# A change to a kernel

A Trainium2 kernel in raw Bass. Each change is traced through the code before it is run; then its result is given, and at the end why.

## The inputs

From the reference program:

~~~python
kernel_name = 'mk_dlrm_tower_d1_rec_r8_0ae9fb'
~~~

The reference program's inputs, by name, type and shape:

~~~text
dense_ctx: float32 [1024, 16]
ids: int32 [1024, 39]
tbl_0: float32 [12500, 16]
tbl_1: float32 [12500, 16]
tbl_2: float32 [1000, 16]
tbl_3: float32 [1000, 16]
tbl_4: float32 [12500, 16]
tbl_5: float32 [1250, 16]
tbl_6: float32 [125000, 16]
tbl_7: float32 [1250, 16]
tbl_8: float32 [1250, 16]
tbl_9: float32 [12500, 16]
tbl_10: float32 [1250, 16]
tbl_11: float32 [125000, 16]
tbl_12: float32 [125000, 16]
tbl_13: float32 [1000, 16]
tbl_14: float32 [12500, 16]
tbl_15: float32 [1250, 16]
tbl_16: float32 [1000, 16]
tbl_17: float32 [12500, 16]
tbl_18: float32 [1000, 16]
tbl_19: float32 [1250, 16]
tbl_20: float32 [12500, 16]
tbl_21: float32 [125000, 16]
tbl_22: float32 [1000, 16]
tbl_23: float32 [1000, 16]
tbl_24: float32 [125000, 16]
tbl_25: float32 [1250, 16]
tbl_26: float32 [125000, 16]
tbl_27: float32 [125000, 16]
tbl_28: float32 [1000, 16]
tbl_29: float32 [12500, 16]
tbl_30: float32 [12500, 16]
tbl_31: float32 [12500, 16]
tbl_32: float32 [1000, 16]
tbl_33: float32 [125000, 16]
tbl_34: float32 [12500, 16]
tbl_35: float32 [1000, 16]
tbl_36: float32 [12500, 16]
tbl_37: float32 [12500, 16]
tbl_38: float32 [12500, 16]
W_top1: float32 [400, 512]
b_top1: float32 [512]
W_top2: float32 [512, 256]
b_top2: float32 [256]
W_top3: float32 [256, 1]
L0_rec_W0: float32 [128, 1521]
L0_rec_b0: float32 [128]
L0_rec_W1: float32 [128, 4992]
L0_rec_b1: float32 [128]
L0_rec_W2: float32 [128, 4992]
L0_rec_b2: float32 [128]
~~~

## The kernel

This version passes the check below. Parts that the changes do not touch are left out, as marked.

~~~python
import concourse.bass as bass
from concourse import mybir
from contextlib import ExitStack
FIELDS, D, H = 39, 16, 128
P = 128
TABLES = FIELDS
def build_tower(nc, dense_ctx, ids, tables, W_top1, b_top1, W_top2, b_top2, W_top3, W0, b0, W1, b1, W2, b2, out):
    f32, f32r, i32 = mybir.dt.float32, mybir.dt.float32r, mybir.dt.int32
    ALU = mybir.AluOpType
    ACT = mybir.ActivationFunctionType
    AX = mybir.AxisListType
    BATCH = ids.shape[0]
    CHUNKS = BATCH // P
    COLS = D * P
    HALF = COLS // 2
    SHIFTS = FIELDS // 2 + 1
    WRAPPED = FIELDS + SHIFTS - 1
    TURNED = max(WRAPPED, P // 2 + 1)
    PER_TILE = P // FIELDS
    PAIR_TILES = -(-SHIFTS // PER_TILE)
    SHIFTS_OF = [min(PER_TILE, SHIFTS - PER_TILE * t) for t in range(PAIR_TILES)]
    ROWS_OF = [n * FIELDS for n in SHIFTS_OF]
    FIRST_SLOTS = 4
    BANK = 512
    GROUP = BANK // H
    GROUPS = -(-FIELDS // GROUP)
    TILES = 2 * PAIR_TILES
# ... lines 28 to 38 stand in the diff
                  for d in range(D)]
    DVE_BEFORE = [[sum(WIDTH[:g]) - ACT_BEFORE[d][g] for g in range(GROUPS + 1)] for d in range(D)]
    TERMS = [ACT_BEFORE[d][GROUPS] + 2 for d in range(D)]
# ... lines 42 to 49 left out
    def summed(c, d, fields):
        if d < 0:
            c, d = c - 1, d + D
# ... lines 53 to 59 stand in the diff
    Y_SLICE, Y_AT = 5, 7
    COPY_SLICE, CUR_FROM, MOVE_SLICE = 2, 4, 5
    X0T_SLICES = (6, 7)
    G_FIRST = 8
# ... lines 64 to 75 left out
    L0_AT = [(1, 2) if d == D - 1 else (3, 5) for d in range(D)]
    X1_HI_AT = {1: (6, 7), 0: (15, 4)}
    X1_LO_AT = {1: (7, 1), 0: (15, 6)}
# ... lines 79 to 91 stand in the diff
    with ctx:
        def sb(name, shape, dt=f32):
            return ctx.enter_context(nc.sbuf_tensor(name, shape, dt))
        def sem(name):
            return ctx.enter_context(nc.semaphore(name))
        w1_hi = sb("w1_hi", [P, FIELDS * H], f32r)
        w1_lo = sb("w1_lo", [P, FIELDS * H], f32r)
# ... lines 99 to 105 stand in the diff
        btop2 = sb("btop2", [P, M2 // P])
        b0_col = sb("b0_col", [P, 1])
        b2_col = sb("b2_col", [P, 1])
# ... lines 109 to 111 left out
        ident = sb("ident", [P, P])
        own = sb("own", [P, SAMPLES_PER_G])
        ids_sb = sb("ids_sb", [P, CHUNKS, FIELDS], i32)
        idx = sb("idx", [P, FIELDS], i32)
# ... lines 116 to 123 stand in the diff
        pairs_lo = sb("pairs_lo", [PER_TILE * FIELDS, 2, HALF], f32r)
        x1_hi = sb("x1_hi", [P, COLS], f32r)
        x1_lo = sb("x1_lo", [P, COLS], f32r)
# ... lines 127 to 141 stand in the diff
        w0_raw = x2_r[:, :, :].rearrange("p g h -> p (g h)")[:, 0:FIELDS * FIELDS]
        more_pairs = x2_r[:, :, :].rearrange("p (s g) h -> p s (g h)", s=2)[0:PER_TILE * FIELDS, :, :]
        v_raw = x2_s[:, :, :].rearrange("p d h -> p (d h)")[:, 0:SHIFTS * FIELDS]
        ring = ctx.enter_context(nc.psum_tensor("ring", [P, RING, BANK], f32))
        l0_ps = ctx.enter_context(nc.psum_tensor("l0_ps", [P, HALF], f32))
        side = ctx.enter_context(nc.psum_tensor("side", [P, 2, BANK], f32))
# ... lines 148 to 154 left out
                    loads(chunk, s) + SLOT_BEFORE[i] + 16 * SHIFTS_OF[TILE[i][1]])
        def loads(chunk, s):
# ... lines 157 to 163 stand in the diff
            sem("consts_made"), sem("zeroed"), sem("own_made"), sem("e_cleared"))
        bias_sums, v_made = sem("bias_sums"), sem("v_made")
# ... lines 166 to 172 stand in the diff
        x1_hi_ready, x1_lo_ready, z0_summed, z0_ready = (
            sem("x1_hi_ready"), sem("x1_lo_ready"), sem("z0_summed"), sem("z0_ready"))
        y_group, act_group, dve_unit = sem("y_group"), sem("act_group"), sem("dve_unit")
        x2_done = sem("x2_done")
# ... lines 177 to 183 stand in the diff
        block = ctx.enter_context(nc.Block())
        def twos(ap):
# ... lines 186 to 191 stand in the diff
        def steps(eng, step):
            step(-1, 1, layer1=False, following=True, previous=False, mlp=False, gathers=True)
            step(0, 0, layer1=True, following=True, previous=False, mlp=False, gathers=True)
            step(1, 1, layer1=True, following=True, previous=True, mlp=False, gathers=True)
            with eng.Fori(2, CHUNKS - 3, 2) as c:
                step(c, 0, layer1=True, following=True, previous=True, mlp=True, gathers=True)
                step(c + 1, 1, layer1=True, following=True, previous=True, mlp=True, gathers=True)
            step(CHUNKS - 2, 0, layer1=True, following=True, previous=True, mlp=True, gathers=False)
            step(CHUNKS - 1, 1, layer1=True, following=False, previous=True, mlp=True, gathers=False)
            step(CHUNKS, 0, layer1=False, following=False, previous=True, mlp=True, gathers=False)
            step(CHUNKS + 1, 1, layer1=False, following=False, previous=False, mlp=True, gathers=False)
        def halves(c, layer1, following):
            return [(1, c)] * layer1 + [(0, c + 1)] * following
# ... lines 205 to 208 left out
        def _(sp):
            sp.dma_start(ids_sb[:, :, :], ids.rearrange("(c p) f -> p c f", p=P)).then_inc(ids_in, 16)
            sp.dma_start(w0_raw, W0).then_inc(w0_in, 16)
            sp.dma_start(w12_raw, W1).then_inc(w1_in, 16)
            col = lambda a: a.rearrange("(p o) -> p o", o=1)
# ... lines 214 to 221 stand in the diff
                sp.dma_start(btop1[:, :], b_top1.rearrange("(t p) -> p t", p=P)).then_inc(top_in, 16)
                sp.dma_start(btop2[:, :], b_top2.rearrange("(t p) -> p t", p=P)).then_inc(top_in, 16)
            sp.wait_ge(setup_ps, SETUP - SETUP_W2)
            sp.dma_start(w12_raw, W2).then_inc(w2_in, 16)
            def step(c, odd, layer1, following, previous, mlp, gathers):
                def pair_tile(chunk, i):
# ... lines 228 to 234 left out
                    for n in range(SHIFTS_OF[t]):
                        s = PER_TILE * t + n
                        sp.dma_start(products[n * FIELDS:(n + 1) * FIELDS, :],
                                     x0_t[s:s + FIELDS, half * HALF:(half + 1) * HALF]).then_inc(loaded, 16)
                def rep(chunk, half):
                    after(sp, x0t_ready, 4 * chunk + 2 * half + 2)
                    after(sp, pair_made, PAIR_TILES * (2 * chunk + half))
                    for n in range(PER_TILE):
                        sp.dma_start(x0_rep[n * FIELDS:(n + 1) * FIELDS, :],
                                     x0_t[0:FIELDS, half * HALF:(half + 1) * HALF]).then_inc(rep_in, 16)
                def x2_write(chunk, q):
                    n = D // QUARTERS
# ... lines 247 to 272 stand in the diff
                    if layer1:
                        rep(c + 1, 0)
# ... lines 275 to 280 left out
                    rep(c + 1, 1)
                    pair_tile(c + 1, PAIR_TILES)
                if layer1 and not following:
                    for q in range(QUARTERS - 1):
                        x2_write(c, q)
            steps(sp, step)
            for c0, c1 in ((0, CHUNKS - 1), (CHUNKS - 1, CHUNKS)):
                sp.wait_ge(y_ready, c1)
                with nc.allow_non_contiguous_dma(reason="a thousand words off the partitions"):
# ... lines 290 to 296 stand in the diff
                nc.gpsimd.indirect_dma_start(
                    e_in[:, f, :], None, tables[f], bass.IndirectOffsetOnAxis(ap=idx[:, f:f + 1], axis=0)
                ).then_inc(gathered, 16)
            pool.wait_ge(ids_in, 16)
            nc.gpsimd.tensor_copy(idx[:, :], ids_sb[:, 0, :]).then_inc(idx_ready, 1)
            nc.gpsimd.memset(ident[:, :], 0.0).then_inc(zeroed, 1)
# ... lines 303 to 309 stand in the diff
            def step(c, odd, layer1, following, previous, mlp, gathers):
                def next_index():
# ... lines 312 to 315 left out
                def multiply_pairs(chunk, i):
                    half, t = TILE[i]
                    n = TILES * chunk + i
                    rows = ROWS_OF[t]
# ... lines 320 to 324 left out
                    nc.gpsimd.tensor_tensor(products[0:rows, :], x0_rep[0:rows, :], products[0:rows, :],
                                            ALU.mult).then_inc(pair_made, 1)
                def lower_pairs(chunk, i):
                    n = TILES * chunk + i
                    rows = ROWS_OF[TILE[i][1]]
                    if isinstance(chunk, int) and chunk == 0 and i == PAIR_TILES + 1:
                        pool.wait_ge(pair_lo, n)
                    after(pool, pair_hi, n + 1)
                    after(pool, pair_used, n - 1)
# ... lines 334 to 357 stand in the diff
                    if gathers and d == INDEX_SLICE - 1:
                        next_index()
                    if gathers and d >= INDEX_SLICE:
# ... lines 361 to 366 left out
        def _(act):
            def setup_copy(batch, dst, rows, width):
                act.wait_ge(setup_ps, batch + 1)
                nc.scalar.activation(dst, ring[0:rows, batch % RING, 0:width], ACT.Copy).then_inc(setup_hi, 1)
            batch = 0
            for q in range(SETUP_V):
                act.wait_ge(setup_ps, batch + 1)
                for i, t in enumerate(range(4 * q, min(4 * q + 4, PAIR_TILES))):
                    rows = ROWS_OF[t]
                    last = nc.scalar.activation(v_hi[0:rows, t, :], ring[0:rows, batch % RING, i * H:(i + 1) * H],
                                                ACT.Copy)
                last.then_inc(setup_hi, 1)
# ... lines 379 to 384 left out
            def step(c, odd, layer1, following, previous, mlp, gathers):
# ... lines 386 to 390 left out
                def move_x0(d):
                    if following and d == MOVE_SLICE:
# ... lines 393 to 395 left out
                        if layer1:
                            act.wait_ge(dve_unit, summed(c, CUR_FROM, 0))
                        nc.scalar.activation(e_mid[:, 0:FIELDS, :], e_in[:, :, :], ACT.Copy)
                        nc.scalar.activation(e_mid[:, FIELDS:WRAPPED, :], e_in[:, 0:WRAPPED - FIELDS, :],
# ... lines 400 to 406 stand in the diff
                        chunk, i = made
                        n = TILES * chunk + i
                        rows = ROWS_OF[TILE[i][1]]
                        after(act, pair_made, n + 1)
                        after(act, pair_used, n - 1)
# ... lines 412 to 423 stand in the diff
                    if following and e in X0T_SLICES:
                        for q in range(2 * X0T_SLICES.index(e), 2 * X0T_SLICES.index(e) + 2):
                            after(act, x0t_ps, 4 * (c + 1) + q + 1)
                            for s in range(2):
# ... lines 428 to 447 stand in the diff
                                             bias=b2_sum[:, 0:1]).then_inc(z2_ready, 1)
                    if mlp and e == DENSE_SLICE:
                        after(act, dense_ps, c - 1)
                        nc.scalar.activation(dense_t, side[0:DENSE, 1, 0:P], ACT.Copy).then_inc(dense_ready, 1)
                    if mlp and e == H1_SLICE:
                        after(act, h1_ps, c - 1)
                        for m in range(M1 // P):
                            last = nc.scalar.activation(h1_sb[:, m, :], side[:, 1, m * P:(m + 1) * P], ACT.Relu,
                                                        bias=btop1[:, m:m + 1])
                        last.then_inc(h1_ready, 1)
                    if mlp and e == H2_SLICE:
                        after(act, h2_ps, c - 1)
                        for m in range(M2 // P):
                            last = nc.scalar.activation(h2_sb[:, m, :], side[:, 0, m * P:(m + 1) * P], ACT.Relu,
                                                        bias=btop2[:, m:m + 1])
                        last.then_inc(h2_ready, 1)
                    if mlp and e == Y_SLICE:
                        after(act, y_ps, c - 1)
                        nc.scalar.activation(y_sb[:, bass.ds(c - 2, 1)], side[:, 1, 0:1], ACT.Copy).then_inc(y_ready, 1)
                for d in range(D):
                    if not layer1:
                        move_x0(d)
                        side_work(d)
                        if following and d == X0T_SLICES[0] + 1:
                            act.wait_ge(x0t_ready, 2)
                            for n in range(PER_TILE):
                                act.dma_start(x0_rep[n * FIELDS:(n + 1) * FIELDS, :],
                                              x0_t[0:FIELDS, 0:HALF]).then_inc(rep_in, 16)
# ... lines 476 to 480 left out
                    n = D * c + d
                    if d == 0:
# ... lines 483 to 489 stand in the diff
                            side_work(d)
                        for half, chunk in halves(c, layer1, following):
# ... lines 492 to 500 left out
                        for i in range(WIDTH[g]):
                            j = GROUP * g + i
# ... lines 503 to 509 stand in the diff
            act.wait_ge(top_in, 96)
            steps(act, step)
        @block.vector
        def _(dve):
            dve.wait_ge(w0_in, 16)
            nc.vector.tensor_copy(v_raw[:, 0:FIELDS], w0_raw[:, 0:FIELDS * FIELDS:FIELDS + 1])
            for s in range(1, SHIFTS):
                for i0, i1, a, b in ((0, FIELDS - s, s, FIELDS * s),
# ... lines 518 to 522 left out
                    last = nc.vector.tensor_tensor(
# ... lines 524 to 526 left out
            last.then_inc(v_made, 1)
            dve.wait_ge(small_in, 48)
# ... lines 529 to 540 stand in the diff
                    dve.wait_ge(setup_hi, t // 4 + 1)
                last = nc.vector.tensor_tensor(v_lo[0:rows, t, :], ring[0:rows, t // 4, t % 4 * H:(t % 4 + 1) * H],
                                               v_hi[0:rows, t, :].bitcast(f32), ALU.subtract)
                if t % 4 == 3 or t == PAIR_TILES - 1:
                    last.then_inc(setup_lo, 1)
# ... lines 546 to 552 left out
            def step(c, odd, layer1, following, previous, mlp, gathers):
# ... lines 554 to 569 left out
                def first_pairs(d, g):
                    made = tile_made(c, d, layer1, following)
                    made_at, lo_at = (8, 9) if d == D - 1 else (MADE_MID, LO_MID)
                    if made and g in (made_at, lo_at):
# ... lines 574 to 576 left out
                        rows = ROWS_OF[t]
                        products, loaded, count = pair_slot(chunk, i)
                        if g == made_at:
                            after(dve, rep_in, 16 * PER_TILE * (2 * chunk + half + 1))
                            after(dve, loaded, count)
                            nc.vector.tensor_tensor(products[0:rows, :], x0_rep[0:rows, :], products[0:rows, :],
                                                    ALU.mult).then_inc(pair_made, 1)
# ... lines 584 to 589 left out
                def sum_terms(e, part):
                    d = e % D
                    if part == 0:
                        after(dve, act_group, scaled(c, e, GROUPS - 1))
                        after(dve, dve_unit, summed(c, e, DVE_BEFORE[d][GROUPS]))
                        if d % (D // QUARTERS) == 0:
                            q = d // (D // QUARTERS)
                            chunk = c if e >= 0 else c - 1
                            after(dve, x2_out[q % 2], 32 * chunk + 16 * (q // 2))
                    h = slice(SUM_WIDTH * part, SUM_WIDTH * (part + 1))
                    a = slice(h.start // 2, h.stop // 2)
                    last = nc.vector.tensor_reduce(
                        twos(x2_s[:, d % X2_SLOTS, h]),
                        terms[:, d % 2, a, 0:TERMS[d], :].rearrange("p a t b -> p a b t"), AX.X, ALU.add)
                    if part == SUM_PARTS - 1:
                        last.then_inc(x2_done, 1)
                def side_work(d, g):
                    for half, chunk in halves(c, layer1, following):
                        if (d, g) == X1_LO_AT[half]:
                            x1_lower(chunk, half)
                        if (d, g) == Z0_AT[half]:
                            z0_half(chunk, half, odd)
                    if not layer1:
# ... lines 613 to 619 stand in the diff
                        dve.wait_ge(e_cur_ready, c + 1)
# ... lines 621 to 623 left out
                    for g in range(GROUPS):
# ... lines 625 to 630 left out
                        for i in range(WIDTH[g]):
                            j = GROUP * g + i
# ... lines 633 to 647 stand in the diff
                        if d or previous:
# ... lines 649 to 655 left out
        def _(pe):
# ... lines 657 to 662 left out
            for q in range(SETUP_V):
                bank_free(batch)
                for i, t in enumerate(range(4 * q, min(4 * q + 4, PAIR_TILES))):
                    x = PER_TILE * FIELDS * t
                    rows = ROWS_OF[t]
                    last = nc.tensor.transpose(ring[0:rows, batch % RING, i * H:(i + 1) * H], v_raw[:, x:x + rows],
# ... lines 669 to 671 left out
            for loaded in (w1_in, w2_in):
                pe.wait_ge(loaded, 16)
                for q in range(GROUPS):
# ... lines 675 to 678 left out
                    last.then_inc(setup_ps, 1)
                    batch += 1
            def step(c, odd, layer1, following, previous, mlp, gathers):
                def layer0(chunk, i, x):
                    half, t = TILE[i]
                    rows = ROWS_OF[t]
# ... lines 685 to 692 left out
                    acc = l0_ps[:, x:x + BANK]
                    nc.tensor.matmul(acc, v_hi[0:rows, t, :], p_hi, start=(t == 0), stop=False)
                    nc.tensor.matmul(acc, v_lo[0:rows, t, :], p_hi, start=False, stop=False)
                    last = nc.tensor.matmul(acc, v_hi[0:rows, t, :], p_lo, start=False, stop=(t == PAIR_TILES - 1))
                    if x:
                        last.then_inc(pair_used, 1)
                def side_work(d, g):
# ... lines 700 to 724 stand in the diff
                        if m == 0:
                            after(pe, z2_ready, c - 1)
# ... lines 727 to 735 stand in the diff
                    if mlp and d == H2_SLICE and g in TWO_AT:
                        after(pe, h1_ready, c - 1)
                        m = TWO_AT.index(g)
                        for k in range(M1 // P):
                            last = nc.tensor.matmul(side[:, 0, m * P:(m + 1) * P],
                                                    wtop2[:, k, m * P:(m + 1) * P], h1_sb[:, k, :],
                                                    start=(k == 0), stop=(k == M1 // P - 1))
                        if m == M2 // P - 1:
                            last.then_inc(h2_ps, 1)
                    if mlp and d == Y_SLICE and g == Y_AT:
                        after(pe, h2_ready, c - 1)
                        for k in range(M2 // P):
                            last = nc.tensor.matmul(side[:, 1, 0:1], h2_sb[:, k, :], wtop3[:, k:k + 1],
                                                    start=(k == 0), stop=(k == M2 // P - 1))
                        last.then_inc(y_ps, 1)
                    if following and d in X0T_SLICES and g in TWO_AT:
                        q = 2 * X0T_SLICES.index(d) + TWO_AT.index(g)
# ... lines 753 to 760 stand in the diff
                            last = nc.tensor.transpose(side[0:TURNED, q % 2, i * P:(i + 1) * P],
# ... lines 762 to 783 stand in the diff
                for d in range(D):
                    if layer1 and d % (D // 2) == 0:
# ... lines 786 to 788 left out
                    x = slice(d * P, (d + 1) * P)
                    for g in range(GROUPS):
# ... lines 791 to 801 stand in the diff
                            else:
                                after(pe, dve_unit, summed(c, e, DVE_BEFORE[e][b + 1]))
                            acc = ring[:, (GROUPS * d + g) % RING, 0:width]
# ... lines 805 to 809 left out
            pe.wait_ge(top_in, 96)
            pe.wait_ge(e_cleared, 1)
# ... lines 812 to 834 left out
~~~

## The check

Each version is built for the chip and then run in the instruction-level simulator with its race detector on. The run must end, and the outputs must be finite and agree with the reference within bounds. A version can fail by a data race, a semaphore race, a deadlock, NaN or inf, wrong values, a read of memory that it has not written, or a refusal by the build. The simulator fills memory that was never written with NaN and refuses most reads of bytes that still belong to an earlier tile.

## Change 1, to the kernel above

~~~diff
--- before.py
+++ after.py
@@ -28,11 +28,18 @@
     TILE = [(half, t) for half in range(2) for t in range(PAIR_TILES)]
     SLOT_BEFORE = [16 * sum(SHIFTS_OF[TILE[k][1]] for k in range(i % 2, i, 2)) for i in range(TILES + 2)]
     RING = 4
-    SAMPLES_PER_G = P // D
-    G_GROUPS = P // SAMPLES_PER_G
+    U_HALVES = 2
+    U_ROWS = P // U_HALVES
+    SAMPLES_PER_G = U_ROWS // D
+    G_GROUPS = U_ROWS // SAMPLES_PER_G
     GCOLS = FIELDS + 1
+    G_COLS = SAMPLES_PER_G * GCOLS
+    G_AT_ONCE = 2
+    G_ROUNDS = G_GROUPS // G_AT_ONCE
+    MATMULS_PER_ROUND = G_AT_ONCE * U_HALVES
     M1, M2 = W_top1.shape[1], W_top2.shape[1]
     DENSE = dense_ctx.shape[1]
+    DENSE_AT = 64
     ACT_GROUPS = [(0, 2, 4, 5, 7, 9) for d in range(D)]
     WIDTH = [min(GROUP, FIELDS - GROUP * g) for g in range(GROUPS)]
     ACT_BEFORE = [[sum(WIDTH[h] for h in range(g) if h in ACT_GROUPS[d]) for g in range(GROUPS + 1)]
@@ -53,7 +60,6 @@
         return sum(v[GROUPS] for v in DVE_BEFORE) * c + sum(v[GROUPS] for v in DVE_BEFORE[:d]) + fields
     TWO_AT = (6, 9)
     Z2_SLICES, Z2_FROM, Z2_AT_ONCE = (0, 1, 2), 4, 2
-    XB_SLICES, XB_AT = (0, 1), 6
     DENSE_SLICE = 2
     H1_SLICE, H1_AT = 3, (6, 7, 8, 9)
     H2_SLICE = 4
@@ -79,13 +85,12 @@
     Z0_AT = {1: (7, 7), 0: (15, 8)}
     MID, MOVE_MID, HI_MID = 3, 2, 5
     MADE_MID, LO_MID = 1, 7
-    BLOCK_FIRST, BLOCK_SLOTS = 7, 3
     GATHERS = (3, 3, 3, 3, 3, 0, 6, 5, 1, 1, 2, 2, 1, 2, 1, 3)
     INDEX_SLICE = 6
     LATE = sum(GATHERS[:INDEX_SLICE])
     assert sum(GATHERS) == FIELDS
     X2_WRITES = {13: 0, 2: 1, 6: 2}
-    X2_LAST_AFTER = 9
+    X2_LAST_AFTER, X0_AFTER = 9, 11
     X2_SLOTS = 8
     QUARTERS = 4
     ctx = ExitStack()
@@ -99,7 +104,7 @@
         w2_t = sb("w2_t", [P, FIELDS * H])
         v_hi = sb("v_hi", [PER_TILE * FIELDS, PAIR_TILES, H], f32r)
         v_lo = sb("v_lo", [PER_TILE * FIELDS, PAIR_TILES, H], f32r)
-        wtop1 = sb("wtop1", [P, 4, M1])
+        wtop1 = sb("wtop1", [P, 3, M1])
         wtop2 = sb("wtop2", [P, M1 // P, M2])
         wtop3 = sb("wtop3", [P, M2 // P])
         btop1 = sb("btop1", [P, M1 // P])
@@ -116,8 +121,13 @@
         e_in = sb("e_in", [P, FIELDS, D])
         e_both = sb("e_both", [P, WRAPPED + FIELDS, D])
         e_mid = e_both[:, 0:WRAPPED, :]
-        e_cur = e_both[:, WRAPPED:WRAPPED + FIELDS, :]
-        x0_t = sb("x0_t", [WRAPPED, COLS])
+        e_cur = e_both[:, WRAPPED:WRAPPED + FIELDS, :].rearrange("p f d -> p (f d)").rearrange(
+            "p (d f) -> p d f", f=FIELDS)
+        x0_wide = sb("x0_wide", [P, COLS])
+        x0_t = x0_wide[0:WRAPPED, :]
+        dense_rows = slice(DENSE_AT, DENSE_AT + DENSE)
+        wdense = x0_wide[dense_rows, 0:M1]
+        dense_t = x0_wide[dense_rows, M1:M1 + P]
         x0_rep = sb("x0_rep", [PER_TILE * FIELDS, HALF])
         pairs = sb("pairs", [PER_TILE * FIELDS, 2, HALF])
         pairs_hi = sb("pairs_hi", [PER_TILE * FIELDS, 2, HALF], f32r)
@@ -127,15 +137,13 @@
         terms = sb("terms", [P, 2, H // 2, max(TERMS), 2])
         x2_s = sb("x2_s", [P, X2_SLOTS, H])
         x2_r = sb("x2_r", [P, G_GROUPS, H])
-        xb = [sb(f"xb{i}", [P, G_GROUPS, FIELDS]) for i in range(2)]
-        blocks = sb("blocks", [P, BLOCK_SLOTS, SAMPLES_PER_G, GCOLS])
+        blocks = sb("blocks", [P, G_GROUPS, SAMPLES_PER_G, GCOLS])
         g_t = sb("g_t", [P, GCOLS, P])
         z0_part = sb("z0_part", [P, P])
         z0 = sb("z0", [P, 2, P])
         dense_raw = sb("dense_raw", [P, DENSE])
         y_sb = sb("y_sb", [P, CHUNKS])
         z2_sb = g_t[:, 0, :]
-        dense_t = g_t[0:DENSE, 1, :]
         h2_sb = g_t[:, 2:2 + M2 // P, :]
         h1_sb = g_t[:, 4:4 + M1 // P, :]
         w12_raw = g_t[:, :, :].rearrange("p j b -> p (j b)")[:, 0:FIELDS * H]
@@ -157,7 +165,8 @@
             elsewhere = sum(16 * SHIFTS_OF[i] for i in range(PAIR_TILES) if i % 2 == s and i % FIRST_SLOTS >= 2)
             return SLOT_BEFORE[TILES + s] * chunk - elsewhere
         y_dram = out.rearrange("(c p) o -> p (c o)", p=P)
-        x2_dram = nc.dram_tensor("x2_scratch", [D, P, H], f32, kind="Internal").ap()
+        x2_dram = nc.dram_tensor("x2_scratch", [U_HALVES, D, SAMPLES_PER_G, G_GROUPS, H], f32, kind="Internal").ap()
+        x0_dram = nc.dram_tensor("x0_scratch", [P, D, FIELDS], f32, kind="Internal").ap()
         w0_in, w1_in, w2_in, ids_in, dense_in, small_in, top_in = (
             sem(n) for n in ("w0_in", "w1_in", "w2_in", "ids_in", "dense_in", "small_in", "top_in"))
         consts_made, zeroed, own_made, e_cleared = (
@@ -166,7 +175,7 @@
         setup_ps, setup_hi, setup_lo = sem("setup_ps"), sem("setup_hi"), sem("setup_lo")
         idx_ready, gathered, e_mid_ready, e_cur_ready = (
             sem("idx_ready"), sem("gathered"), sem("e_mid_ready"), sem("e_cur_ready"))
-        x0t_ps, x0t_ready, xb_ps, xb_ready = sem("x0t_ps"), sem("x0t_ready"), sem("xb_ps"), sem("xb_ready")
+        x0t_ps, x0t_ready = sem("x0t_ps"), sem("x0t_ready")
         rep_in = sem("rep_in")
         pair_in = [sem(f"pair_in{s}") for s in range(FIRST_SLOTS)]
         pair_made, pair_hi, pair_lo, pair_used = sem("pair_made"), sem("pair_hi"), sem("pair_lo"), sem("pair_used")
@@ -177,7 +186,7 @@
         x2_out = [sem(f"x2_out{i}") for i in range(2)]
         x2_in = sem("x2_in")
         dense_ps, dense_ready = sem("dense_ps"), sem("dense_ready")
-        block_made, g_ps, g_ready = sem("block_made"), sem("g_ps"), sem("g_ready")
+        x0_out, blocks_in, g_ps, g_ready = sem("x0_out"), sem("blocks_in"), sem("g_ps"), sem("g_ready")
         z2_ps, z2_ready, h1_ps, h1_ready, h2_ps, h2_ready, y_ps, y_ready, y_out = (
             sem(n) for n in ("z2_ps", "z2_ready", "h1_ps", "h1_ready", "h2_ps", "h2_ready", "y_ps", "y_ready",
                              "y_out"))
@@ -186,6 +195,8 @@
             return ap.rearrange("p (a b) -> p a b", b=2)
         def term(d, t):
             return terms[:, d % 2, :, t, :]
+        def scale_of(j, d):
+            return e_mid[:, j, d:d + 1] if d < CUR_FROM else e_cur[:, d, j:j + 1]
         def after(eng, semaphore, count):
             if not isinstance(count, int) or count > 0:
                 eng.wait_ge(semaphore, count)
@@ -214,8 +225,8 @@
             sp.dma_start(b0_col[:, :], col(b0)).then_inc(small_in, 16)
             sp.dma_start(b2_col[:, :], col(b2)).then_inc(small_in, 16)
             sp.dma_start(b1_rows[:, :], b1.rearrange("(o h) -> o h", o=1).to_broadcast([P, H])).then_inc(small_in, 16)
-            sp.dma_start(wtop1[:, 0:3, :], W_top1[0:3 * P, :].rearrange("(t p) m -> p t m", p=P)).then_inc(top_in, 16)
-            sp.dma_start(wtop1[0:DENSE, 3, :], W_top1[3 * P:, :]).then_inc(top_in, 16)
+            sp.dma_start(wtop1[:, :, :], W_top1[0:3 * P, :].rearrange("(t p) m -> p t m", p=P)).then_inc(top_in, 16)
+            sp.dma_start(wdense, W_top1[3 * P:, :]).then_inc(top_in, 16)
             sp.dma_start(wtop2[:, :, :], W_top2.rearrange("(t p) m -> p t m", p=P)).then_inc(top_in, 16)
             with nc.allow_non_contiguous_dma(reason="a few hundred words onto the partitions"):
                 sp.dma_start(wtop3[:, :], W_top3.rearrange("(t p) o -> p (t o)", p=P)).then_inc(top_in, 16)
@@ -247,26 +258,43 @@
                     after(sp, x2_done, D * chunk + n * (q + 1))
                     after(sp, x2_in, 16 * chunk)
                     x = n * q % X2_SLOTS
-                    sp.dma_start(x2_dram[n * q:n * (q + 1), :, :].rearrange("d b h -> b d h"),
-                                 x2_s[:, x:x + n, :]).then_inc(x2_out[q % 2], 16)
+                    for u in range(U_HALVES):
+                        sp.dma_start(x2_dram[u, n * q:n * (q + 1), :, :, :].rearrange("d v g h -> (v g) d h"),
+                                     x2_s[U_ROWS * u:U_ROWS * (u + 1), x:x + n, :]).then_inc(x2_out[q % 2], 16)
                 def x2_back():
                     x2_write(c - 1, QUARTERS - 1)
                     for i in range(2):
-                        after(sp, x2_out[i], 32 * c)
-                    after(sp, g_ps, G_GROUPS * (c - 1))
+                        after(sp, x2_out[i], 64 * c)
+                    after(sp, g_ps, U_HALVES * G_GROUPS * (c - 1))
                     sp.dma_start(x2_r[:, :, :],
-                                 x2_dram.rearrange("d (b g) h -> (d b) g h", g=G_GROUPS)
-                                 ).then_inc(x2_in, 16)
+                                 x2_dram.rearrange("u d v g h -> (u d v) g h")).then_inc(x2_in, 16)
+                def x0_write():
+                    after(sp, e_cur_ready, c + 1)
+                    after(sp, blocks_in, 16 * U_HALVES * SAMPLES_PER_G * c)
+                    sp.dma_start(x0_dram, e_cur).then_inc(x0_out, 16)
+                def blocks_back():
+                    after(sp, x0_out, 16 * c)
+                    after(sp, g_ps, U_HALVES * G_GROUPS * (c - 1))
+                    for u in range(U_HALVES):
+                        for v in range(SAMPLES_PER_G):
+                            b = U_ROWS * u + G_GROUPS * v
+                            sp.dma_start(
+                                blocks[U_ROWS * u + v:U_ROWS * (u + 1):SAMPLES_PER_G, :, v, 0:FIELDS],
+                                x0_dram[b:b + G_GROUPS, :, :].rearrange("g d f -> d g f")).then_inc(blocks_in, 16)
                 if mlp:
                     after(sp, dense_ps, c - 2)
                     sp.dma_start(dense_raw[:, :], dense_ctx[bass.ds((c - 2) * P, P), :]).then_inc(dense_in, 16)
                 if previous and not layer1:
+                    blocks_back()
                     x2_back()
                 if layer1:
                     for i in range(PAIR_TILES + 1, TILES):
                         pair_tile(c, i)
                         if previous and i == X2_LAST_AFTER:
                             x2_back()
+                            blocks_back()
+                        if i == X0_AFTER:
+                            x0_write()
                         if following and i in X2_WRITES:
                             x2_write(c, X2_WRITES[i])
                 if following:
@@ -290,7 +318,8 @@
                     sp.dma_start(y_dram[:, c0:c1], y_sb[:, c0:c1]).then_inc(y_out, 16)
             sp.wait_ge(y_out, 32)
             for i in range(2):
-                sp.wait_ge(x2_out[i], 32 * CHUNKS)
+                sp.wait_ge(x2_out[i], 64 * CHUNKS)
+            sp.wait_ge(x0_out, 16 * CHUNKS)
         @block.gpsimd
         def _(pool):
             def gather(chunk, f):
@@ -303,7 +332,7 @@
             pool.wait_ge(zeroed, 1)
             nc.gpsimd.affine_select(out=ident[:, :], in_=ident[:, :], compare_op=ALU.not_equal, fill=1.0, base=0,
                                     pattern=[[-1, P]], channel_multiplier=1).then_inc(consts_made, 1)
-            nc.gpsimd.memset(e_cur, 0.0).then_inc(e_cleared, 1)
+            nc.gpsimd.memset(e_both[:, WRAPPED:WRAPPED + FIELDS, :], 0.0).then_inc(e_cleared, 1)
             pool.wait_ge(idx_ready, 1)
             for f in range(FIELDS):
                 gather(0, f)
@@ -334,24 +363,10 @@
                     nc.gpsimd.tensor_tensor(pairs_lo[0:rows, i % 2, :], pair_slot(chunk, i)[0][0:rows, :],
                                             pairs_hi[0:rows, i % 2, :].bitcast(f32),
                                             ALU.subtract).then_inc(pair_lo, 1)
-                def make_block(g):
-                    n = G_GROUPS * (c - 1) + g
-                    if g == 0:
-                        after(pool, xb_ready, 2 * c)
-                        pool.wait_ge(own_made, 3)
-                    after(pool, g_ps, n - min(g, BLOCK_SLOTS - 1))
-                    shape = [P, SAMPLES_PER_G, FIELDS]
-                    nc.gpsimd.tensor_tensor(
-                        blocks[:, g % BLOCK_SLOTS, :, 0:FIELDS],
-                        xb[1 - odd][:, g:g + 1, :].to_broadcast(shape),
-                        own[:, :].unsqueeze(2).to_broadcast(shape), ALU.mult).then_inc(block_made, 1)
                 for d in range(D):
                     made = tile_made(c, d, layer1, following) if layer1 else None
                     if made:
                         multiply_pairs(*made)
-                    if previous and BLOCK_FIRST <= d < BLOCK_FIRST + G_GROUPS // 2:
-                        for i in range(2):
-                            make_block(2 * (d - BLOCK_FIRST) + i)
                     if layer1 and following and d < INDEX_SLICE:
                         for f in range(FIELDS - LATE + sum(GATHERS[:d]), FIELDS - LATE + sum(GATHERS[:d + 1])):
                             gather(c + 1, f)
@@ -400,7 +415,9 @@
                                              ACT.Copy).then_inc(e_mid_ready, 1)
                     if layer1 and d == COPY_SLICE:
                         after(act, dve_unit, summed(c, 0, 0))
-                        nc.scalar.activation(e_cur[:, :, :], e_mid[:, 0:FIELDS, :], ACT.Copy).then_inc(e_cur_ready, 1)
+                        after(act, x0_out, 16 * c)
+                        nc.scalar.activation(e_cur, e_mid[:, 0:FIELDS, :].rearrange("p f d -> p d f"),
+                                             ACT.Copy).then_inc(e_cur_ready, 1)
                 def pair_upper(d):
                     made = tile_made(c, d, layer1, following)
                     if made:
@@ -412,12 +429,14 @@
                         nc.scalar.activation(pairs_hi[0:rows, i % 2, :], pair_slot(chunk, i)[0][0:rows, :],
                                              ACT.Copy).then_inc(pair_hi, 1)
                 def evacuate_g(chunk, r):
-                    for g in (r, r + 1):
-                        after(act, g_ps, G_GROUPS * chunk + g + 1)
-                        after(act, y_ps, chunk)
+                    after(act, g_ps, MATMULS_PER_ROUND * (G_ROUNDS * chunk + r + 1))
+                    after(act, y_ps, chunk)
+                    for u in range(U_HALVES):
+                        to = g_t[:, :, U_ROWS * u:U_ROWS * (u + 1)].rearrange("p j (v g) -> p j v g", g=G_GROUPS)
                         nc.scalar.activation(
-                            g_t[:, :, g::G_GROUPS],
-                            side[:, g % 2, 0:SAMPLES_PER_G * GCOLS].rearrange("p (b j) -> p j b", j=GCOLS),
+                            to[:, :, :, G_AT_ONCE * r:G_AT_ONCE * (r + 1)],
+                            side[:, u, 0:G_AT_ONCE * G_COLS].rearrange("p (g v j) -> p j v g", j=GCOLS,
+                                                                       v=SAMPLES_PER_G),
                             ACT.Copy).then_inc(g_ready, 1)
                 def side_work(d):
                     e = d - 1
@@ -428,20 +447,12 @@
                                 if layer1:
                                     after(act, pair_in[s], loads(c + 1, s))
                             after(act, rep_in, 16 * PER_TILE * 2 * (c + 1))
-                            after(act, xb_ps, 2 * (c + 1))
                             nc.scalar.activation(x0_t[:, q * BANK:(q + 1) * BANK], side[0:WRAPPED, q % 2, :],
                                                  ACT.Copy).then_inc(x0t_ready, 1)
-                    if layer1 and e in XB_SLICES:
-                        n = G_GROUPS // 2
-                        q = XB_SLICES.index(e)
-                        after(act, xb_ps, 2 * c + q + 1)
-                        after(act, block_made, G_GROUPS * (c - 1))
-                        nc.scalar.activation(xb[odd][:, n * q:n * (q + 1), :], side[:, 1, 0:n * FIELDS],
-                                             ACT.Copy).then_inc(xb_ready, 1)
                     if mlp and e < 0:
-                        evacuate_g(c - 2, G_GROUPS - 2)
+                        evacuate_g(c - 2, G_ROUNDS - 1)
                     if previous and G_FIRST <= e:
-                        evacuate_g(c - 1, 2 * (e - G_FIRST))
+                        evacuate_g(c - 1, e - G_FIRST)
                     if mlp and e == Z2_SLICES[-1]:
                         after(act, z2_ps, c - 1)
                         nc.scalar.activation(z2_sb, side[:, 0, 0:P], ACT.Identity,
@@ -483,7 +494,6 @@
                         act.wait_ge(e_mid_ready, c + 1)
                     if d == CUR_FROM:
                         act.wait_ge(e_cur_ready, c + 1)
-                    e_of = e_mid if d < CUR_FROM else e_cur
                     after(act, x2_done, n - 1)
                     for g in range(GROUPS):
                         if g == MID:
@@ -503,7 +513,7 @@
                             last = nc.scalar.activation(term(d, ACT_BEFORE[d][g] + i),
                                                         twos(ring[:, (GROUPS * d + g) % RING, i * H:(i + 1) * H]),
                                                         ACT.Copy,
-                                                        scale=e_of[:, j, d:d + 1])
+                                                        scale=scale_of(j, d))
                         last.then_inc(act_group, 1)
             act.wait_ge(small_in, 48)
             act.wait_ge(bias_sums, 2)
@@ -529,12 +539,13 @@
             nc.vector.tensor_scalar(b0_sum[:, :], b0_col[:, :], float(D), None, ALU.mult).then_inc(bias_sums, 1)
             nc.vector.tensor_scalar(b2_sum[:, :], b2_col[:, :], float(D), None, ALU.mult).then_inc(bias_sums, 1)
             dve.wait_ge(consts_made, 1)
-            nc.vector.tensor_reduce(own[:, :], ident[:, :].rearrange("p (d b) -> p b d", d=D), AX.X,
+            nc.vector.tensor_reduce(own[:, :], ident[:, :].rearrange("p (k v) -> p v k", v=SAMPLES_PER_G), AX.X,
                                     ALU.add).then_inc(own_made, 1)
-            dve.wait_ge(own_made, 1)
-            for i in range(BLOCK_SLOTS):
-                last = nc.vector.tensor_copy(blocks[:, i, :, FIELDS], own[:, :])
-            last.then_inc(own_made, 2)
+            nc.vector.memset(blocks[:, :, :, :].rearrange("p g v j -> p (g v j)"), 0.0).then_inc(own_made, 1)
+            dve.wait_ge(own_made, 2)
+            nc.vector.tensor_copy(
+                blocks[:, :, :, FIELDS],
+                own[:, :].unsqueeze(1).to_broadcast([P, G_GROUPS, SAMPLES_PER_G])).then_inc(own_made, 1)
             for t in range(PAIR_TILES):
                 rows = ROWS_OF[t]
                 if t % 4 == 0:
@@ -613,7 +624,6 @@
                         first_pairs(d, g)
                 for d in range(D):
                     n = D * c + d
-                    e_of = e_mid if d < CUR_FROM else e_cur
                     if layer1 and d == 0:
                         dve.wait_ge(e_mid_ready, c + 1)
                     if layer1 and d == CUR_FROM:
@@ -633,15 +643,15 @@
                             y = twos(ring[:, (GROUPS * d + g) % RING, i * H:(i + 1) * H])
                             acc = term(d, TERMS[d] - 2 + unit % 2)
                             if unit == 0:
-                                nc.vector.scalar_tensor_tensor(out=acc, in0=y, scalar=e_of[:, j, d:d + 1],
+                                nc.vector.scalar_tensor_tensor(out=acc, in0=y, scalar=scale_of(j, d),
                                                                in1=twos(b1_rows[:, :]), op0=ALU.mult,
                                                                op1=ALU.add).then_inc(dve_unit, 1)
                             elif unit == 1:
-                                nc.vector.tensor_scalar(acc, y, e_of[:, j, d:d + 1], None,
+                                nc.vector.tensor_scalar(acc, y, scale_of(j, d), None,
                                                         ALU.mult).then_inc(dve_unit, 1)
                             else:
                                 after(dve, dve_unit, summed(c, d, unit - 1))
-                                nc.vector.scalar_tensor_tensor(out=acc, in0=y, scalar=e_of[:, j, d:d + 1],
+                                nc.vector.scalar_tensor_tensor(out=acc, in0=y, scalar=scale_of(j, d),
                                                                in1=acc, op0=ALU.mult,
                                                                op1=ALU.add).then_inc(dve_unit, 1)
                             unit += 1
@@ -700,25 +710,15 @@
                     if mlp and d in Z2_SLICES:
                         j0 = Z2_AT_ONCE * (GROUPS * Z2_SLICES.index(d) + g - Z2_FROM)
                         if j0 == 0:
-                            after(pe, g_ready, G_GROUPS * (c - 1))
+                            after(pe, g_ready, U_HALVES * G_ROUNDS * (c - 1))
                         for j in range(max(j0, 0), min(j0 + Z2_AT_ONCE, FIELDS)):
                             last = nc.tensor.matmul(side[:, 0, 0:P], w2_t[:, j * H:(j + 1) * H], g_t[:, j, :],
                                                     start=(j == 0), stop=(j == FIELDS - 1))
                             if j == FIELDS - 1:
                                 last.then_inc(z2_ps, 1)
-                    if layer1 and d in XB_SLICES and g == XB_AT:
-                        q = XB_SLICES.index(d)
-                        n = G_GROUPS // 2
-                        for i in range(n):
-                            r = q * n + i
-                            last = nc.tensor.transpose(side[:, 1, i * FIELDS:(i + 1) * FIELDS],
-                                                       x0_t[0:FIELDS, r::G_GROUPS],
-                                                       ident[0:FIELDS, 0:FIELDS])
-                        last.then_inc(xb_ps, 1)
                     if mlp and d == DENSE_SLICE and g == GROUPS - 1:
                         after(pe, dense_in, 16 * (c - 1))
-                        if layer1:
-                            after(pe, xb_ready, 2 * (c + 1))
+                        after(pe, g_ready, U_HALVES * G_ROUNDS * (c - 1))
                         nc.tensor.transpose(side[0:DENSE, 1, 0:P], dense_raw[:, :], ident[:, :]).then_inc(dense_ps, 1)
                     if mlp and d == H1_SLICE and g in H1_AT:
                         m = H1_AT.index(g)
@@ -727,9 +727,8 @@
                             after(pe, z0_ready, c - 1)
                             after(pe, dense_ready, c - 1)
                         for k, z in enumerate((z0[:, odd, :], g_t[:, FIELDS, :], z2_sb, dense_t)):
-                            rows = DENSE if k == 3 else P
-                            last = nc.tensor.matmul(side[:, 1, m * P:(m + 1) * P],
-                                                    wtop1[0:rows, k, m * P:(m + 1) * P], z,
+                            w = wdense if k == 3 else wtop1[:, k, :]
+                            last = nc.tensor.matmul(side[:, 1, m * P:(m + 1) * P], w[:, m * P:(m + 1) * P], z,
                                                     start=(k == 0), stop=(k == 3))
                         if m == M1 // P - 1:
                             last.then_inc(h1_ps, 1)
@@ -753,8 +752,7 @@
                         if q == 0:
                             after(pe, h2_ready, c - 1)
                             after(pe, y_ready, c - 1)
-                            after(pe, xb_ready, 2 * (c + 1))
-                            after(pe, g_ready, G_GROUPS * (c - 1))
+                            after(pe, g_ready, U_HALVES * G_ROUNDS * (c - 1))
                             after(pe, e_mid_ready, c + 2)
                         after(pe, x0t_ready, 4 * (c + 1) + q - 1)
                         for i in range(4):
@@ -762,22 +760,24 @@
                                                        e_both[:, 0:TURNED, 4 * q + i], ident[:, :])
                         last.then_inc(x0t_ps, 1)
                     if previous and G_FIRST <= d and g in TWO_AT:
-                        r = 2 * (d - G_FIRST) + TWO_AT.index(g)
-                        if r == 0:
+                        r = d - G_FIRST
+                        i = TWO_AT.index(g)
+                        if r == 0 and i == 0:
                             if following:
                                 after(pe, x0t_ready, 4 * (c + 2))
-                            elif layer1:
-                                after(pe, xb_ready, 2 * (c + 1))
                             after(pe, h2_ready, c - 1)
                             after(pe, y_ready, c - 1)
                             after(pe, x2_in, 16 * c)
-                        n = G_GROUPS * (c - 1) + r
-                        after(pe, block_made, n + 1)
-                        if r >= 2:
-                            after(pe, g_ready, n - 1)
-                        nc.tensor.matmul(side[:, r % 2, 0:SAMPLES_PER_G * GCOLS], x2_r[:, r, :],
-                                         blocks[:, r % BLOCK_SLOTS, :, :].rearrange("p b j -> p (b j)"),
-                                         start=True, stop=True).then_inc(g_ps, 1)
+                            after(pe, blocks_in, 16 * U_HALVES * SAMPLES_PER_G * c)
+                            pe.wait_ge(own_made, 3)
+                        if r and i == 0:
+                            after(pe, g_ready, U_HALVES * (G_ROUNDS * (c - 1) + r))
+                        n = G_AT_ONCE * r + i
+                        for u in range(U_HALVES):
+                            p = slice(U_ROWS * u, U_ROWS * (u + 1))
+                            nc.tensor.matmul(side[:, u, G_COLS * i:G_COLS * (i + 1)], x2_r[p, n, :],
+                                             blocks[p, n, :, :].rearrange("p v j -> p (v j)"),
+                                             start=True, stop=True).then_inc(g_ps, 1)
                     used = tile_multiplied(c, d, layer1, following)
                     if used and g in L0_AT[d]:
                         layer0(*used, L0_AT[d].index(g) * BANK)
@@ -791,11 +791,6 @@
                         if layer1:
                             width = WIDTH[g] * H
                             w = slice(g * BANK, g * BANK + width)
-                            if d in XB_SLICES and g == XB_AT:
-                                after(pe, x0t_ready, 4 * (c + 1))
-                                after(pe, xb_ready, 2 * c + XB_SLICES.index(d))
-                                if mlp:
-                                    after(pe, g_ready, G_GROUPS * (c - 1))
                             e, b = (d, g - RING) if g >= RING else (d - 1, g - RING + GROUPS)
                             if b in ACT_GROUPS[e]:
                                 after(pe, act_group, scaled(c, e, b))
~~~

### Trace

1. The hunks in order.
- Constants: samples split into two halves of 64 rows. `SAMPLES_PER_G` goes 8 to 4, `G_GROUPS` stays 16, `G_COLS`=160, `G_ROUNDS`=8, `MATMULS_PER_ROUND`=4, `DENSE_AT`=64.
- `XB_*` and `BLOCK_*` go; `X0_AFTER`=11 comes.
- `wtop1` loses a quarter; `e_cur` becomes a (d f) view; `x0_wide` holds `x0_t`, `wdense` and `dense_t`.
- `xb` goes; `blocks` grows to [128,16,4,40].
- `x2_dram` is reshaped; `x0_dram` is added.
- Semaphores: `xb_ps`, `xb_ready` and `block_made` go; `x0_out` and `blocks_in` come.
- SP: each `x2_write` becomes two DMAs; `x0_write` and `blocks_back` are new; the `x2_out` totals become 64 per chunk.
- Pool: `make_block` goes; the memset target changes.
- ACT: `e_cur` copy, `evacuate_g`, no xb copy, `scale_of`.
- DVE: `own`, memset and copy into `blocks`, `scale_of`.
- PE: z2 and dense waits, h1 operands, G matmuls as two row halves into `side` banks 0 and 1.

2. Space. `blocks` is 16·4·40·4 = 10240 bytes against 3·8·40·4 = 3840, so +6400. `xb` frees 2·16·39·4 = 4992. `wtop1` frees 4·M1; `H1_AT` has four entries for M1 // P, so M1=512 and 2048 bytes go. `own` loses 16. `x0_wide` has the same 8 KiB per partition. The total shrinks.

3. Do the dense rows collide with `x0_t`? `x0_t` is rows 0:58, and `wdense` and `dense_t` start at row 64, in columns 0:512 and 512:640. ACT writes `x0_t` from `side[0:WRAPPED]` only, though PE turns 65 rows. The h1 matmul has `wdense` and `dense_t` both starting at partition 64, a legal row tile. DENSE is `dense_ctx.shape[1]`, 16 by the inputs; it must be at most 64. `wdense` is loaded under `top_in`, and PE waits `top_in` 96. Closed as far as printed.

4. Is the G layout right? Row p = 64u+4d+v of `x2_r` holds sample 64u+16v+g at group g, from "u d v g h -> (u d v) g h". The write "d v g h -> (v g) d h" puts local sample 16v+g there. `blocks_back` starts at `U_ROWS * u + v` with step 4, giving 16 rows indexed by d, from `x0_dram[b:b+16]` as "d g f", b=64u+16v. The two agree. `own[p, v]` sums `ident[p, 4k+v]` and is 1 exactly when p mod 4 = v, so column 39 gives the plain sum over d. Other entries stay zero from the memset. Values agree.

5. G matmuls in PSUM. Half u=0 reads partitions 0:64 and writes bank 0; u=1 reads 64:128 and writes bank 1. The Trainium skill's PSUM page warns of different row tiles writing one bank; here each has its own. Two groups i=0,1 fill columns 0:320 of 512, each with start and stop, so clearing bits loses no data. ACT reads after `g_ps` 4·(8·chunk+r+1), and the next round waits `g_ready` 2·(8(c-1)+r). Closed.

6. New semaphores. At step c=0, `x0_write` waits `e_cur_ready` 1 and lifts `x0_out` to 16. At c=1, i=9 `blocks_back` waits `x0_out` 16 and `g_ps` 0, issues 8 DMAs, `blocks_in`=128; then i=11 `x0_write` waits 128·1, the full total. ACT's copy at c=1 waits `x0_out` 16, so the DMA has read `e_cur`. PE waits `blocks_in` 128·c and `own_made` 3. `own_made` goes 1, 2, then 3 after the wait. The memset of `blocks` precedes the DMA fill, because SP first waits `x2_out`, which follows DVE's `x2_done`. No cycle appears here.

7. `e_cur` order. `scale_of` reads `e_cur[:, d, j:j+1]`, which matches the copy "p f d -> p d f". The transpose's 65 columns still touch the same first e_cur bytes as before, cleared by the pool memset. Closed.

8. `x2_out`, whose increments doubled. Writer:
`for u in range(U_HALVES): sp.dma_start(...).then_inc(x2_out[q % 2], 16)`.
One quarter now adds 32 and one chunk 64 on each semaphore. The waits in `x2_back` (`64 * c`) and at the end (`64 * CHUNKS`) moved. Which other line waits? DVE's `sum_terms` has
`after(dve, x2_out[q % 2], 32 * chunk + 16 * (q // 2))`,
and no hunk touches it. It guards reuse of the `x2_s` slots: `X2_SLOTS`=8, quarters of 4 slices.

9. Run that wait. Chunk 0, d=0 and d=4: count 0, slots are fresh. Chunk 0, d=8 (q=2): slot 8%8=0, still the source of quarter 0's two DMAs. Both add 16 to `x2_out[0]`, with nothing between them. The full count is 32; DVE waits for 16. Is 16 one particular DMA? The Trainium skill's DMA page says completion is not FIFO per issuing engine, and that two in-flight DMAs sharing a semaphore can fill a count together before either has landed. So 16 may come from u=0, from u=1, or from a mixture. Different increments can meet the wait.

10. Does another edge save it? DVE's other waits there are `act_group` and `dve_unit`, which come from compute, not from SP's DMAs. The tensor_reduce then writes all 128 partitions of slot 0, while the u=1 DMA may still read rows 64:128. `x2_in` is not waited by DVE here. Nothing printed closes it.

11. Later trips worsen. Chunk 0, d=12 waits 16 on `x2_out[1]` likewise. Chunk 1, d=0 needs 64 on `x2_out[0]` and waits 32, already reached by quarter 0 of chunk 0; quarter 2's DMAs are not ordered against the overwrite at all. A middle chunk c waits 32c where 64c is needed, which frees it altogether.

12. Weighing. Layout, space, PSUM and the new handshakes hold. The stale count in `sum_terms` is the fault, present on every schedule. Its first meeting is the chunk 0, d=8 wait of 16, with two unordered DMA increments of 16 on one semaphore; the unordered overwrite of `x2_s` comes just after it. The forecast is a semaphore race at that wait, with a data race on `x2_s` as the close alternative if the detector treats the two DMAs as ordered.

Verdict before the run: it fails with a semaphore race (chance of passing: 4 in 100).

### Result

The version failed with a semaphore race.

~~~text
SemaphoreRace: DVE (I-7095) waits for semaphore $139 x2_out0 >= 16, which can be met by SP (I-132) (incremented it to 16) and also by SP (I-133) (incremented it to 32): on hardware the wait may pass after either.
~~~

## Trying a fix

Steps 8 to 11 found it. `x2_out0` is `x2_out[0]`, the `>= 16` is the DVE wait in `sum_terms`, and SP's I-132 and I-133 are likely quarter 0's two half writes. The wait needs 64 per chunk and 32 per quarter; the other printed waits already have 64.

~~~diff
--- before.py
+++ after.py
@@ -607,5 +607,5 @@
                             q = d // (D // QUARTERS)
                             chunk = c if e >= 0 else c - 1
-                            after(dve, x2_out[q % 2], 32 * chunk + 16 * (q // 2))
+                            after(dve, x2_out[q % 2], 64 * chunk + 32 * (q // 2))
                     h = slice(SUM_WIDTH * part, SUM_WIDTH * (part + 1))
                     a = slice(h.start // 2, h.stop // 2)
~~~

At q=2 of chunk 0 the wait becomes 32, the full total of both halves of quarter 0; at q=0 of chunk 1 it is 64. The next write on that semaphore needs a later `x2_done`, so it cannot fill the count early, and needs no new slot. The remaining risk is a second fault hidden by the early stop, in the `blocks` or `x0_dram` handshakes or in left-out lines. A pass is likely. Chance of passing: 86 in 100.

The patched version passed the check.

The pass confirms, in the simulator, that the new count removes the refusal and that no fault behind it shows in this check; the patched version was not run on a chip. The patch cures the fault: DVE now waits for both halves of each write it guards, no more. It gives up no part of the split and only the unsafe overlap of a half write with the overwrite of its slot. No other printed wait on `x2_out` needs mending.

## Why change 1 failed

The message gives the rule: a wait that either of two increments can meet is refused. Where the counted increments are those of DMAs, as here, an increment left out of the count is safe only if ordered after the wait or after the counted ones. Before the change a quarter was one DMA, and the next on its semaphore needed a later `x2_done`. A chip could be harmed (not run): DVE may overwrite rows still being read, and from chunk 1 quarter 2 is unguarded.

The trace in hindsight. The forecast was right. Step 8 decided it, by asking which line still waits on the doubled semaphore; step 9 ran it to the exact wait in the message. Recounted: 32 per quarter, 64 per chunk and semaphore, 128 on `blocks_in`, and 6400 − 4992 − 2048 − 16 = −656 bytes.

Step 3 rested on DENSE, which is 16 by the printed inputs. The overwrite of `x2_s` named in steps 10 to 12 is the consequence of the same stale count. The patched version changes that count alone and passes, which supports, in the simulator, the layout, matmul and handshake checks of steps 4 to 7.

To carry over. When a change splits one DMA into several that increment the same semaphore, recompute every wait on that semaphore on all engines, including those in lines the diff does not touch. Each wait must ask for the full total up to and including the DMAs it guards, and any increment it leaves out must be ordered after the wait or after the counted increments.
